# A change to a kernel

A Trainium2 kernel in raw Bass. Each change is traced through the code before it is run; then its result is given, and at the end why.

## The inputs

From the reference program:

~~~python
kernel_name = 'mk_macaron_d2_jaxref_r8_f7df9a'
~~~

The reference program's inputs, by name, type and shape:

~~~text
L0_attn_x: float32 [2, 1024, 256]
L0_attn_ln1_g: float32 [256]
L0_attn_ln1_b: float32 [256]
L0_attn_ln2_g: float32 [256]
L0_attn_ln2_b: float32 [256]
L0_attn_tm_decay: float32 [256]
L0_attn_tm_first: float32 [256]
L0_attn_tm_mk: float32 [1, 1, 256]
L0_attn_tm_mv: float32 [1, 1, 256]
L0_attn_tm_mr: float32 [1, 1, 256]
L0_attn_Wk: float32 [256, 256]
L0_attn_Wv: float32 [256, 256]
L0_attn_Wr: float32 [256, 256]
L0_attn_Wo: float32 [256, 256]
L0_attn_cm_mk: float32 [1, 1, 256]
L0_attn_cm_mr: float32 [1, 1, 256]
L0_attn_Wkey: float32 [1024, 256]
L0_attn_Wval: float32 [256, 1024]
L0_attn_Wcr: float32 [256, 256]
L0_ffn_gate_w: float32 [256, 8]
L0_ffn_w_gate: float32 [8, 256, 176]
L0_ffn_w_up: float32 [8, 256, 176]
L0_ffn_w_down: float32 [8, 176, 256]
L0_ffn_sw_gate: float32 [256, 352]
L0_ffn_sw_up: float32 [256, 352]
L0_ffn_sw_down: float32 [352, 256]
L1_attn_W_in: float32 [768, 256]
L1_attn_b_in: float32 [768]
L1_attn_W_out: float32 [256, 256]
L1_attn_b_out: float32 [256]
L1_ffn_gate_w: float32 [256, 32]
L1_ffn_wg: float32 [32, 256, 96]
L1_ffn_wu: float32 [32, 256, 96]
L1_ffn_wd: float32 [32, 96, 256]
L1_ffn_sg: float32 [256, 192]
L1_ffn_su: float32 [256, 192]
L1_ffn_sd: float32 [192, 256]
~~~

## The kernel

This version passes the check below. Parts that the changes do not touch are left out, as marked.

~~~python
import math
from contextlib import ExitStack
import concourse.bass as bass
from concourse import mybir
F32 = mybir.dt.float32
F32R = mybir.dt.float32r
I32 = mybir.dt.int32
ACT = mybir.ActivationFunctionType
ALU = mybir.AluOpType
AX = mybir.AxisListType
P = 128
D = 256
KD = D // P
BATCH, SEQ = 2, 1024
NTOK = BATCH * SEQ
BT = 512
NB = NTOK // BT
NT = BT // P
TT = NTOK // P
ST = SEQ // P
# ... lines 21 to 28 left out
        self.E, self.K, self.H, self.parts = experts, top, width, parts
# ... lines 30 to 35 left out
        self.NG = NT * top
        self.early = [min(self.PAIRS, (top * (t + 1) + experts) // 2) for t in range(TT)]
LY = [Layer(8, 2, 176, 2), Layer(32, 6, 96, 1)]
LAYER = [LY[0], LY[0], LY[1], LY[1]]
PAIR0 = [0, LY[0].PAIRS, 2 * LY[0].PAIRS, 2 * LY[0].PAIRS + LY[1].PAIRS]
GATHER0 = [0, NB * LY[0].NG, 2 * NB * LY[0].NG, 2 * NB * LY[0].NG + NB * LY[1].NG]
SH0, SH1 = 3, 2
CW0 = 3 * D
H1 = LY[1].H
EWS = 4 * H1 + D
HID = 8
SQW = KD * D
# ... lines 48 to 55 left out
        self.i, self.kind, self.f, self.b, self.c, self.bank, self.group = i, kind, f, b, c, bank, group
        self.first, self.last = c == 0, c == n - 1
        self.prods = prods
        self.H = H1 if kind == "s1" else P
def chunk_table():
    table, runs, group, prods = [], {}, [0], [0]
    def add(key, kind, f, b, n, banks):
        first = len(table)
# ... lines 64 to 82 left out
CH, RUN = chunk_table()
# ... lines 84 to 89 left out
def program(nc, x_in, w0s, w0e, wsq, wa0, w1, wsh1, win, wout, gate0, gate1, vecs, rope, bcol, brow, ident_in, tri_in, cvec_in, xd, yd, out):
    place = [32 * -(-nc.sbuf_base // 32)]
    def sb(name, shape, dt, at=None):
        size = 4
        for n in shape[1:]:
            size *= n
        if at is None:
            at = place[0]
            place[0] += 32 * -(-size // 32)
        return nc.alloc_sbuf_tensor_at(name, shape, dt, offset=at)
    def area(at):
        upto = [at]
        def inside(name, shape, dt):
            n = 4 * math.prod(shape[1:])
            at = upto[0]
            upto[0] += 32 * -(-n // 32)
            return sb(name, shape, dt, at)
        return inside, upto
    with ExitStack() as ctx:
# ... lines 109 to 112 left out
        ones = one[:, 0:1].broadcast_to([P, P])
# ... lines 114 to 116 left out
        graw = [sb("graw0", [P, KD, 8], F32), sb("graw1", [P, KD, 32], F32)]
# ... lines 118 to 124 left out
        mask = sb("mask", [P, NT, 32], F32R)
# ... lines 126 to 145 left out
        XT = sb("XT", [P, TT, D], F32)
        xnt = sb("xnt", [P, TT, D], F32)
# ... lines 148 to 150 left out
        WH = sb("WH", [P, HID * 2 * SQW], F32R)
# ... lines 152 to 155 left out
        tb_at = place[0]
# ... lines 157 to 166 left out
        inside, upto = area(r2_at + NB * 4 * KD * BT * 2)
# ... lines 168 to 170 left out
        inside, upto = area(s_at)
# ... lines 172 to 175 left out
        inside, upto = area(r2_at)
        XA = inside("XA", [P, 2, NT, D], F32)
# ... lines 178 to 185 left out
        XH, XP = {}, {}
        for b in range(NB):
            XH[0, b] = sb(f"XH0_{b}", [P, 2, KD, BT], F32R, r2_at + b * 8192)
            XP[b] = sb(f"XP{b}", [P, KD, BT], F32, r2_at + b * 8192 + 4096)
        inside, upto = area(r1_at)
        OPC = [inside(f"OPC{i}", [P, 2, KD, BT], F32R) for i in range(2)]
        XH[1, 0] = inside("XH1_0", [P, 2, KD, BT], F32R)
        XH[1, 1] = inside("XH1_1", [P, 2, KD, BT], F32R)
        assert upto[0] <= tb_at
        XH[1, 2] = sb("XH1_2", [P, 2, KD, BT], F32R, kw_at)
        XH[1, 3] = sb("XH1_3", [P, 2, KD, BT], F32R, r2_at)
# ... lines 197 to 205 stand in the diff
        COS = inside("COS", [P, SEQ], F32)
        SIN = inside("SIN", [P, SEQ], F32)
        WOUT = inside("WOUT", [P, KD, D], F32)
        WSH = inside("WSH", [P, KD, D], F32)
        BCOL = inside("BCOL", [P, 8], F32)
        BROW = inside("BROW", [P, D], F32)
        XF = inside("XF", [P, 2, KD, BT], F32)
        assert upto[0] <= tb_at
        qt_at = upto[0]
        QT = inside("QT", [P, 2, KD, BT], F32)
        KB = inside("KB", [P, 2, KD, BT], F32)
        SQ = inside("SQ", [P, KD, BT], F32)
        TA = inside("TA", [P, BT], F32)
        TB = inside("TB", [P, BT], F32)
        RN = inside("RN", [P, NT], F32)
        X32 = inside("X32", [P, KD, BT], F32)
        assert upto[0] <= tb_end, (upto[0], tb_end)
        inside, upto = area(r1_at)
# ... lines 224 to 234 stand in the diff
        def halves(ch):
            if ch.kind == "s0":
                at = lambda part, a, n: W0S[:, (2 * ch.c + part) * CW0 + a:(2 * ch.c + part) * CW0 + a + n]
                return ([[at(p, k * P, P) for p in range(2)] for k in range(KD)],
                        [[at(p, D + k * P, P) for p in range(2)] for k in range(KD)],
                        [at(p, 2 * D, D) for p in range(2)])
            if ch.kind == "s1":
                at = lambda part, a, n, h=P: WS1[0:h, (2 * ch.c + part) * EWS + a:(2 * ch.c + part) * EWS + a + n]
# ... lines 243 to 245 left out
            at = lambda part, a, n: WH[:, (2 * ch.c + part) * SQW + a:(2 * ch.c + part) * SQW + a + n]
# ... lines 247 to 252 left out
        def tiles_of(b):
            return slice(b * NT, (b + 1) * NT)
        consts_in, consts_ready, raw_in = sem("consts_in"), sem("consts_ready"), sem("raw_in")
        x_landed = [sem(f"x_landed{b}") for b in range(NB)]
        raw_landed = [sem(f"raw_landed{i}") for i in range(SH0)]
        wa_in, x_split = sem("wa_in"), sem("x_split")
        hi_split, w_ready = sem("hi_split"), sem("w_ready")
        w0e_in, wsq_in, w1_in, sh1_in, att_in = sem("w0e_in"), sem("wsq_in"), sem("w1_in"), sem("sh1_in"), sem("att_in")
# ... lines 261 to 263 left out
        g_used, out_sent, dv = sem("g_used"), sem("out_sent"), sem("dv")
        class NormSems:
            def __init__(self, name):
                self.var, self.inv, self.scale = sem(name + "_var"), sem(name + "_inv"), sem(name + "_scale")
                self.rows, self.turned = sem(name + "_rows"), sem(name + "_turned")
                self.hi, self.lo = sem(name + "_hi"), sem(name + "_lo")
        F_NORM = [NormSems(f"nf{f}") for f in range(4)]
        T1_NORM, T2_NORM, AT_NORM = NormSems("nt1"), NormSems("nt2"), NormSems("nat")
        class RouteSems:
            def __init__(self):
                self.logits = sem("rt_logits")
                self.zed = sem("rt_zed")
                self.score = sem("rt_score")
                self.mask = sem("rt_mask")
# ... lines 278 to 352 left out
        RT, CK, TL, A0, A1 = RouteSems(), ChunkSems(), TileSems(), Mix0Sems(), AttnSems()
        pieces = [(w0s[c], W0S, 2 * c * CW0, CW0) for c in range(SH0)] + [(wa0[h], WH, 2 * h * SQW, SQW) for h in range(HID)]
        SPLIT0, SPLIT1 = SH0, SH0 + HID
# ... lines 356 to 365 left out
        def _(sp):
# ... lines 367 to 378 left out
            rows, left = NTOK, LY[0].ROWS
# ... lines 380 to 387 left out
            def tiles(f, between=None):
                ly = LAYER[f]
                sp.wait_ge(scattered[f], 16 * NB * ly.NG)
                for i in range(ly.PAIRS):
                    q = PAIR0[f] + i
                    if i >= X_RING:
                        sp.wait_ge(TL.turned, q - X_RING + 1)
                    sp.dma_start(xd_in[:, q % X_RING], pairs_of(xd[f // 2])[i]).then_inc(TL.landed[q % X_RING], 16)
                    if between:
                        between(i)
# ... lines 398 to 433 left out
        def _(pool):
            def split(i, raw, dst, start, n):
                nc.gpsimd.tensor_scalar(dst[:, start:start + n], raw, 1.0, 0.0, ALU.mult, ALU.add).then_inc(hi_split, 1)
                pool.wait_ge(hi_split, i + 1)
                nc.gpsimd.tensor_tensor(dst[:, start + n:start + 2 * n], raw, dst[:, start:start + n].bitcast(F32),
                                        ALU.subtract).then_inc(w_ready, 1)
# ... lines 440 to 445 left out
            def inverse(norm, b):
                pool.wait_ge(norm.var, b + 1)
                power(rs[:, 1, tiles_of(b)], rs[:, 0, tiles_of(b)], NT).then_inc(norm.inv, 1)
# ... lines 449 to 452 left out
            def scatter(f, b):
                ly = LAYER[f]
                if b == 0 and f % 2 == 0:
                    pool.wait_ge(filled[f // 2], 16 * (-(-ly.ROWS // NTOK)))
                pool.wait_ge(RT.slots, NB * f + b + 1)
                pool.wait_ge(F_NORM[f].rows, NT * (b + 1))
                for t in range(b * NT, (b + 1) * NT):
                    for k in range(ly.K):
                        nc.gpsimd.indirect_dma_start(xd[f // 2][:, :], bass.IndirectOffsetOnAxis(ap=slot_of[:, t, k:k + 1], axis=0),
                                                     xnt[:, t, :], None).then_inc(scattered[f], 16)
            def gather(f, t):
                ly = LAYER[f]
                sent_upto(pool, PAIR0[f] + ly.early[t])
                for m in range(t * ly.K, (t + 1) * ly.K):
                    _, k, n = gather_of(f, m)
                    if n >= G_RING:
                        pool.wait_ge(g_used, n - G_RING + 1)
                    nc.gpsimd.indirect_dma_start(G[:, n % G_RING, :], None, yd[f // 2][0:ly.early[t] * 2 * P, :],
                                                 bass.IndirectOffsetOnAxis(ap=slot_of[:, t, k:k + 1], axis=0)).then_inc(g_landed[n % G_RING], 16)
# ... lines 472 to 485 left out
            pool.wait_ge(w_ready, SPLIT1)
# ... lines 487 to 489 left out
            def difference(b, which, done):
                nc.gpsimd.tensor_tensor(Dl[:, :, :], Hb[which][:, :, 1:BT + 1], Hb[which][:, :, 0:BT], ALU.subtract).then_inc(done, 1)
            for s in range(STAGES):
# ... lines 493 to 502 left out
                if 0 <= b2 < NB:
# ... lines 504 to 508 left out
                    difference(b2, 1, A0.dl2)
                    pool.wait_ge(T2_NORM.rows, NT * (b2 + 1))
                    pool.wait_ge(A0.xa, b2 + 1)
                    nc.gpsimd.tensor_tensor(XT[:, tiles_of(b2), :], XT[:, tiles_of(b2), :], XA[:, b2 % 2], ALU.add).then_inc(A0.xx, 1)
                if b1 + 1 < NB:
# ... lines 514 to 525 stand in the diff
                if t in (5, 9, 13):
                    inverse(AT_NORM, (t - 5) // 4)
            for b in range(NB):
                scatter(3, b)
            for t in range(TT):
                gather(3, t)
        @block.tensor
        def _(pe):
            mm = nc.tensor.matmul
            def turn(norm, b, src, bank):
                pe.wait_ge(norm.rows, NT * (b + 1))
                for k in range(KD):
                    for a in range(NT):
                        last = nc.tensor.transpose(ps[:, bank + k, a * P:(a + 1) * P], src[:, b * NT + a, k * P:(k + 1) * P], ident[:, :])
                last.then_inc(norm.turned, 1)
            def logits(f, b, bank):
                ly = LAYER[f]
                pe.wait_ge(F_NORM[f].lo, b + 1)
                for a in range(NT):
                    terms = [(x, g, k) for x, g in ((0, 0), (0, 1), (1, 0)) for k in range(KD)]
                    for i, (x, g, k) in enumerate(terms):
# ... lines 547 to 565 stand in the diff
            def gate_up(ch, ahead):
                if ch.kind == "c":
                    if ch.first:
                        pe.wait_ge(w_ready, SPLIT1)
                    pe.wait_ge(T2_NORM.lo, ch.b + 1)
                    x = OPC[ch.b % 2]
                else:
                    if ch.first:
                        pe.wait_ge(w_ready, SPLIT0 if ch.kind == "s0" else SPLIT2)
                    pe.wait_ge(F_NORM[ch.f].lo, ch.b + 1)
                    x = XH[ch.f, ch.b]
                for old in ahead:
                    if old.kind == "c":
                        pe.wait_ge(CK.silu, old.i + 1)
                    else:
                        pe.wait_ge(CK.prod, old.prods)
# ... lines 582 to 588 left out
                last.then_inc(CK.gu, 1)
            def down(ch):
                if ch.first:
                    pe.wait_ge(CK.sum, ch.group)
                    for h in range(2):
                        mm(ps[:, YB + h, :], one[64:P, 0:1].broadcast_to([64, P]), tri[64:P, 0:64].unsqueeze(1).broadcast_to([64, 8, 64]), start=True, stop=False)
                pe.wait_ge(CK.lo, ch.i + 1)
# ... lines 596 to 600 left out
                last.then_inc(CK.down, 1)
# ... lines 602 to 607 left out
            def shared(f, b):
                chunks = RUN["s", f, b][0]
                for i, ch in enumerate(chunks):
                    gate_up(ch, taken_over(ch))
                    if i >= 1:
                        down(chunks[i - 1])
                down(chunks[-1])
# ... lines 615 to 622 left out
            def tiles(f, beside=None):
# ... lines 624 to 628 left out
                def turned(q):
# ... lines 630 to 685 left out
            def first_prepare():
                chunks = [ch for b in range(NB) for ch in RUN["s", 0, b][0]]
                def turned(b):
                    if b:
                        pe.wait_ge(F_NORM[0].hi, b)
                    turn(F_NORM[0], b, xnt, B_BANK)
                def first_logits(b):
                    pe.wait_ge(F_NORM[0].hi, b + 1)
                    if b:
                        pe.wait_ge(RT.zed, b)
                    E = LY[0].E
# ... lines 697 to 700 left out
                    last.then_inc(RT.logits, 1)
                def ranked(b):
                    if b:
                        pe.wait_ge(RT.slots, b)
                    rank(0, b, A_BANK + 1)
                def chunk(k):
                    if k == SH0:
                        pe.wait_ge(RT.zed, NB)
                        pe.wait_ge(RT.slots, NB)
# ... lines 710 to 723 left out
                ranked(2)
                chunk(1)
                ranked(3)
                for k in range(2, len(chunks)):
                    chunk(k)
                    if k == 5:
# ... lines 730 to 752 stand in the diff
                    for k in range(KD):
                        last = mm(ps[:, A_BANK + m, :], square(i, k, m * P, P), src[:, k, :], start=(k == 0), stop=(k == KD - 1))
                last.then_inc(done, 1)
            def to_rows(b, i, src, done, ready, bank):
                pe.wait_ge(ready, b + 1)
                for a in range(NT):
                    for k in range(KD):
                        last = mm(ps[:, bank + a // 2, (a % 2) * D:(a % 2 + 1) * D], src[:, k, a * P:(a + 1) * P], square(i, k, 0, D),
                                  start=(k == 0), stop=(k == KD - 1))
                last.then_inc(done, 1)
            def mixing():
# ... lines 764 to 770 left out
                for s in range(STAGES):
# ... lines 772 to 774 left out
                    for j in range(max(8, len(chunks))):
# ... lines 776 to 790 left out
                        if j == 3 and rr:
                            if t2:
                                pe.wait_ge(A0.aff2, b2 + 1)
                            elif r == NB - 1:
                                pe.wait_ge(RT.mask, NB + NB)
# ... lines 796 to 861 left out
            def logits_of(b):
                pe.wait_ge(F_NORM[3].hi, b + 1)
                E = LY[1].E
# ... lines 865 to 883 left out
            def window():
                n = len(SETS)
                attend(0, 0, 2 * n)
                pe.wait_ge(AT_NORM.hi, 2)
                turn(AT_NORM, 2, xnt, B_BANK)
                project_out(0)
                pe.wait_ge(AT_NORM.hi, 3)
# ... lines 891 to 899 left out
                pe.wait_ge(F_NORM[3].lo, 2)
# ... lines 901 to 905 left out
                pe.wait_ge(AT_NORM.hi, 4)
# ... lines 907 to 913 left out
                pe.wait_ge(RT.slots, NB * 3 + NB)
                expert_row(3, A_BANK)
            pe.wait_ge(consts_in, 48)
            pe.wait_ge(consts_ready, 1)
            first_prepare()
            pe.wait_ge(CK.sum, GROUP["s", 0, 3] + 1)
            tiles(0)
            pe.wait_ge(TL.y, PAIR0[1])
            mixing()
# ... lines 923 to 931 stand in the diff
            pe.wait_ge(CK.sum, GROUP["s", 3, 3] + 1)
            tiles(3)
        @block.scalar
        def _(act):
            fn = nc.scalar.activation
            def std(norm, b):
                act.wait_ge(norm.var, b + 1)
                fn(rs[:, 3, tiles_of(b)], rs[:, 0, tiles_of(b)], ACT.Sqrt).then_inc(norm.inv, 1)
            def rows(norm, b, src):
                act.wait_ge(norm.scale, b + 1)
                for a in range(NT):
                    t = b * NT + a
                    fn(xnt[:, t, :], src[:, a, :], ACT.Identity, bias=rs[:, 2, t:t + 1], scale=rs[:, 1, t:t + 1]).then_inc(norm.rows, 1)
            def high(f, b, bank):
                act.wait_ge(F_NORM[f].turned, b + 1)
                fn(XH[f, b][:, 0], ps[:, bank:bank + 2, :], ACT.Copy).then_inc(F_NORM[f].hi, 1)
            def score(f, b, bank):
                E = LAYER[f].E
                if f < 2:
                    act.wait_ge(RT.zed, NB * f + b + 1)
                    fn(sc[:, tiles_of(b), 0:E], sc[:, tiles_of(b), 0:E], ACT.Exp).then_inc(RT.score, 1)
                else:
                    act.wait_ge(RT.logits, NB * f + b + 1)
                    fn(sc[:, tiles_of(b), 0:E], ps[:, bank, 0:NT * E].rearrange("p (t e) -> p t e", t=NT), ACT.Sigmoid).then_inc(RT.score, 1)
            def silu(ch):
                act.wait_ge(CK.gu, ch.i + 1)
                if ch.i >= 2:
                    act.wait_ge(CK.lo, ch.i - 1)
                fn(S_of[ch.kind][0:ch.H, ch.i % 2, :], ps[0:ch.H, ch.bank, :], ACT.Silu).then_inc(CK.silu, 1)
            def hidden(ch):
                if ch.kind == "c":
                    act.wait_ge(CK.silu, ch.i + 1)
                else:
                    act.wait_ge(CK.prod, ch.prods)
                if ch.i >= 2:
                    act.wait_ge(CK.down, ch.i - 1)
                fn(HL_of[ch.kind][0:ch.H, 0, ch.i % 2, :], S_of[ch.kind][0:ch.H, ch.i % 2, :], ACT.Copy).then_inc(CK.hi, 1)
            def shared(f, b):
                chunks = RUN["s", f, b][0]
                for i, ch in enumerate(chunks):
                    silu(ch)
                    if i:
                        hidden(chunks[i - 1])
                hidden(chunks[-1])
            def first_prepare():
# ... lines 977 to 979 left out
                def plain(b):
                    act.wait_ge(F_NORM[0].turned, b + 1)
                    fn(XP[b][:, :, :], ps[:, B_BANK:B_BANK + 2, :], ACT.Copy).then_inc(F_NORM[0].hi, 1)
                def split_high(b):
                    act.wait_ge(F_NORM[0].hi, b + 1)
                    fn(XH[0, b][:, 0], XP[b][:, :, :], ACT.Copy).then_inc(x_split, 1)
# ... lines 986 to 999 left out
                score(0, 2, A_BANK)
                plain(3)
                split_high(1)
                score(0, 3, A_BANK)
                for k in range(len(chunks)):
                    chunk(k)
                    if k == 1:
                        split_high(2)
# ... lines 1008 to 1031 stand in the diff
                hth = THT if f < 2 else 2
                n_h = 2 * ly.parts * P
                def turned(q):
                    act.wait_ge(TL.turned, q + 1)
                    if q >= 2:
                        act.wait_ge(TL.gu, q - 1)
                    fn(xT[:, q % 2].rearrange("p a k t -> p (a k t)"), ps[:, TX, :], ACT.Copy).then_inc(TL.xT, 1)
                def hturned(q):
# ... lines 1040 to 1042 left out
                    fn(hT[0:ly.part, q % 2].rearrange("p a t -> p (a t)")[:, 0:n_h], ps[0:ly.part, hth, 0:n_h], ACT.Copy).then_inc(TL.hT, 1)
                def gate(q):
                    act.wait_ge(TL.gu, q + 1)
# ... lines 1046 to 1051 left out
                    fn(hid[:, q % 2, :, 0:ly.H], src, ACT.Silu).then_inc(TL.silu, 1)
# ... lines 1053 to 1176 left out
            def plain(b):
                act.wait_ge(F_NORM[3].turned, b + 1)
                if b:
                    act.wait_ge(RT.logits, NB * 3 + b)
                fn(X32[:, :, :], ps[:, B_BANK:B_BANK + 2, :], ACT.Copy).then_inc(F_NORM[3].hi, 1)
            def split_high(b):
                fn(XH[3, b][:, 0], ps[:, B_BANK:B_BANK + 2, :], ACT.Copy).then_inc(RT.zed, 1)
# ... lines 1184 to 1186 left out
            def window():
# ... lines 1188 to 1211 left out
                rows(F_NORM[3], 3, XT[:, tiles_of(3), :])
                score(3, 2, A_BANK + 1)
                plain(3)
                split_high(3)
                score(3, 3, A_BANK + 1)
                for b in range(NB):
                    shared(3, b)
            act.wait_ge(consts_ready, 1)
# ... lines 1220 to 1227 stand in the diff
        @block.vector
        def _(dve):
            tt, ts, stt, copy = nc.vector.tensor_tensor, nc.vector.tensor_scalar, nc.vector.scalar_tensor_tensor, nc.vector.tensor_copy
            class Steps:
                def __init__(self):
# ... lines 1233 to 1248 left out
            def stats(norm, b, src):
                moments(b, src)
                ts(rs[:, 0, tiles_of(b)], mv[:, tiles_of(b), 1], EPS, None, ALU.add).then_inc(norm.var, 1)
            def offsets(norm, b, root=False):
                dve.wait_ge(norm.inv, b + 1)
                if root:
                    st.do(nc.vector.reciprocal(rs[:, 1, tiles_of(b)], rs[:, 3, tiles_of(b)]))
                    st.sync()
                stt(rs[:, 2, tiles_of(b)], mv[:, tiles_of(b), 0], -1.0, rs[:, 1, tiles_of(b)], ALU.mult, ALU.mult).then_inc(norm.scale, 1)
            def lead_stats(b):
                if b:
                    dve.wait_ge(T1_NORM.rows, NT * b)
# ... lines 1261 to 1274 left out
            def low(f, b, bank):
                dve.wait_ge(F_NORM[f].hi, b + 1)
                tt(XH[f, b][:, 1], ps[:, bank:bank + 2, :], XH[f, b][:, 0].bitcast(F32), ALU.subtract).then_inc(F_NORM[f].lo, 1)
            def zed(f, b, bank):
                E = LAYER[f].E
                logit = ps[:, bank, 0:NT * E].rearrange("p (t e) -> p t e", t=NT)
                dve.wait_ge(RT.logits, NB * f + b + 1)
                st.do(nc.vector.tensor_reduce(smax[:, :], logit, AX.X, ALU.max))
                st.sync()
                tt(sc[:, tiles_of(b), 0:E], logit, smax[:, :].unsqueeze(2).broadcast_to([P, NT, E]), ALU.subtract).then_inc(RT.zed, 1)
            def chosen(f, b):
# ... lines 1286 to 1288 left out
                dve.wait_ge(RT.score, NB * f + b + 1)
# ... lines 1290 to 1308 left out
                if b or f:
                    dve.wait_ge(RT.ranked, NB * f + b)
                now, nxt, couple = prefix[b % 2], prefix[(b + 1) % 2], pick[:, 0:2, :]
                f32 = lambda v: v.bitcast(F32)
                if b == 0:
                    st.do(nc.vector.memset(f32(now[:, 0, 0:E]), 0.0))
                st.do(ts(mask[:, :, 0:E], rest[:, :, 0:E], -2.0, None, ALU.is_equal))
                st.sync()
                st.do(tt(now[:, 1, 0:E], f32(now[:, 0, 0:E]), f32(mask[:, 0, 0:E]), ALU.add))
                st.do(tt(couple[:, :, 0:E], f32(mask[:, 0:NT:2, 0:E]), f32(mask[:, 1:NT:2, 0:E]), ALU.add))
                st.sync()
                st.do(tt(now[:, 2, 0:E], f32(now[:, 0, 0:E]), couple[:, 0, 0:E], ALU.add))
                st.do(tt(couple[:, 1, 0:E], couple[:, 0, 0:E], couple[:, 1, 0:E], ALU.add))
# ... lines 1322 to 1328 stand in the diff
                flat = lambda v: v[:, :, :].rearrange("p t e -> p (t e)")[:, 0:n]
                by_tile = lambda v: v.rearrange("p (t e) -> p t e", t=NT)
                more, room, opened, upto = flat(eq[0]), flat(eq[1]), flat(pick), flat(rest)
                at = lambda v, t: v[:, t * E:(t + 1) * E]
# ... lines 1333 to 1339 stand in the diff
                    st.do(nc.vector.memset(pages[:, :], 0.0))
                dve.wait_ge(RT.ranked, NB * f + b + 1)
                st.do(ts(bs, total, 1.0 / P, ROUND, ALU.mult, ALU.add))
                st.sync()
                st.do(ts(now, bs, -ROUND, None, ALU.add))
                st.sync()
                st.do(tt(more, now, old, ALU.subtract))
# ... lines 1347 to 1376 left out
                ts(slot_of[:, tiles_of(b), :], v8[:, tiles_of(b), :], -1.0, BIG, ALU.mult, ALU.add).then_inc(RT.slots, 1)
# ... lines 1378 to 1397 left out
            def experts(f, bank):
                dve.wait_ge(RT.erow, f + 1)
                copy(emap[0:1, 0:LAYER[f].TILES], ps[0:1, bank, 0:LAYER[f].TILES]).then_inc(RT.emap, 1)
            def weights(f, b):
                ly = LAYER[f]
                E, K = ly.E, ly.K
                for k in range(0, K, 2):
                    for i in range(2):
                        st.do(tt(eq[i][:, :, 0:E], val[:, tiles_of(b), 0:E], v8[:, tiles_of(b), k + i:k + i + 1].broadcast_to([P, NT, E]), ALU.is_equal))
                    st.sync()
                    for i in range(2):
                        st.do(tt(eq[i][:, :, 0:E], eq[i][:, :, 0:E], sc[:, tiles_of(b), 0:E], ALU.mult))
                    st.sync()
                    for i in range(2):
                        st.do(nc.vector.tensor_reduce(wt[:, tiles_of(b), k + i], eq[i][:, :, 0:E], AX.X, ALU.add))
                    st.sync()
                stt(wt[:, tiles_of(b), 0:K], wt[:, tiles_of(b), 0:K], 0.5, tot[:, 1, tiles_of(b)].unsqueeze(2).broadcast_to([P, NT, K]),
                    ALU.mult, ALU.mult).then_inc(RT.wt, 1)
            def prod(ch):
                if ch.kind == "c":
                    return
                dve.wait_ge(CK.silu, ch.i + 1)
                rows = S_of[ch.kind][0:ch.H, ch.i % 2, :]
                tt(rows, rows, ps[0:ch.H, ch.bank + 1, :], ALU.mult).then_inc(CK.prod, 1)
            def low_hidden(ch):
                dve.wait_ge(CK.hi, ch.i + 1)
                hl = HL_of[ch.kind]
                tt(hl[0:ch.H, 1, ch.i % 2, :], S_of[ch.kind][0:ch.H, ch.i % 2, :], hl[0:ch.H, 0, ch.i % 2, :].bitcast(F32), ALU.subtract).then_inc(CK.lo, 1)
            def finish(ch):
                rows = XT[:, tiles_of(ch.b), :].rearrange("p a d -> p (a d)")
                sums = ps[:, YB:YB + 2, :].rearrange("p a n -> p (a n)")
                dve.wait_ge(CK.down, ch.i + 1)
                if ch.kind == "c":
# ... lines 1431 to 1435 left out
                    stt(rows, gate, 0.5, rows, ALU.mult, ALU.add).then_inc(CK.sum, 1)
                else:
                    stt(rows, sums, 0.5, rows, ALU.mult, ALU.add).then_inc(CK.sum, 1)
            def shared(f, b):
                chunks = RUN["s", f, b][0]
                for i, ch in enumerate(chunks):
                    prod(ch)
                    if i:
                        low_hidden(chunks[i - 1])
                low_hidden(chunks[-1])
                finish(chunks[-1])
            def gathered(f, m):
                t, k, n = gather_of(f, m)
                if m % LAYER[f].NG == 0:
                    dve.wait_ge(RT.wt, NB * f + t // NT + 1)
                    dve.wait_ge(CK.sum, GROUP["s", f, t // NT] + 1)
                dve.wait_ge(g_landed[n % G_RING], 16 * (n // G_RING + 1))
# ... lines 1453 to 1460 stand in the diff
                q0, q1 = PAIR0[f], PAIR0[f] + ly.PAIRS
                ty = TY if f < 2 else 3
                done = [0]
                def gated(q):
                    dve.wait_ge(TL.silu, q + 1)
                    if f < 2:
                        src = ps[:, TGU:TGU + 2, ly.H:2 * ly.H]
                    else:
                        src = ps[:, TGU, 0:4 * ly.H].rearrange("p (a u h) -> p a u h", a=2, u=2)[:, :, 1, :]
                    tt(hid[:, q % 2, :, 0:ly.H], hid[:, q % 2, :, 0:ly.H], src, ALU.mult).then_inc(TL.hid, 1)
                def rows(q):
                    dve.wait_ge(TL.down, q + 1)
                    if q >= Y_RING:
                        dve.wait_ge(TL.sent[q % Y_RING], 16 * (q // Y_RING))
                    copy(yo[:, q % Y_RING].rearrange("p a d -> p (a d)"), ps[:, ty, :]).then_inc(TL.y, 1)
                for q in range(q0, q1):
                    gated(q)
                    if q > q0:
                        rows(q - 1)
                    if f < 2 and q - q0 < NB:
                        weights(f, q - q0)
                    for _ in range(per_pair):
                        m = done[0]
                        if m < NB * ly.NG and q - q0 >= ly.early[m // ly.K] + after:
                            gathered(f, m)
                            done[0] += 1
                    if beside:
                        beside(q - q0)
                rows(q1 - 1)
                return done[0]
            def first_prepare():
                chunks = [ch for b in range(NB) for ch in RUN["s", 0, b][0]]
                def first_stats(b):
                    dve.wait_ge(x_landed[b], 16)
                    stats(F_NORM[0], b, XT[:, tiles_of(b), :])
                def split_low(b):
                    dve.wait_ge(x_split, b + 1)
                    dve.wait_ge(RT.logits, b + 1)
                    tt(XH[0, b][:, 1], XP[b][:, :, :], XH[0, b][:, 0].bitcast(F32), ALU.subtract).then_inc(F_NORM[0].lo, 1)
# ... lines 1500 to 1529 left out
                for k in range(2, len(chunks)):
                    chunk(k)
                    if k == 3:
                        split_low(2)
                    if k == 6:
                        split_low(3)
                        experts(0, B_BANK)
                low_hidden(chunks[-1])
# ... lines 1538 to 1566 stand in the diff
                return last
            def mixing():
                stream, summed = [], []
                def finished(lag):
                    while len(summed) > lag:
# ... lines 1572 to 1574 left out
                dve.wait_ge(w_ready, SPLIT1)
                lead_stats(0)
                lead_offsets(0)
                for s in range(STAGES):
# ... lines 1579 to 1581 left out
                    for j in range(max(8, len(chunks))):
# ... lines 1583 to 1601 left out
                        if j == 2 and nn:
                            dve.wait_ge(CK.sum, GROUP["c", n] + 1)
# ... lines 1604 to 1637 left out
                        if j == 7 and t1:
                            rows = XA[:, b1 % 2].rearrange("p a d -> p (a d)")
# ... lines 1640 to 1686 left out
            def added(s, h):
                rows = XT[:, s * ST + 2 * h:s * ST + 2 * h + 2, :].rearrange("p t d -> p (t d)")
# ... lines 1689 to 1696 left out
            def first_turns(i):
                NG = LY[1].NG
# ... lines 1699 to 1709 left out
            def window(first):
                f = 3
                NG = LY[1].NG
# ... lines 1713 to 1787 left out
            for l in range(2):
                st.do(tt(gsplit[l][:, 1], graw[l][:, :, :], gsplit[l][:, 0].bitcast(F32), ALU.subtract))
            copy(tri[:, :], val[:, 2:6, :].rearrange("p a e -> p (a e)")).then_inc(consts_ready, 1)
            dve.wait_ge(consts_in, 48)
            first_prepare()
            m = tiles(0, 2, 3)
# ... lines 1794 to 1803 stand in the diff
            gathered_all(3, m)
def by_k(w):
    return w.reshape(KD, P, -1).transpose(1, 0, 2).reshape(P, -1)
def padded(w, axis, n):
    import numpy as np
# ... lines 1809 to 1811 left out
def expert_table(gate, up, down, ly):
    import numpy as np
    E, H = ly.E, ly.H
    gu = np.concatenate([gate, up], axis=2).reshape(E, KD, P, 2 * H).transpose(0, 2, 1, 3).reshape(E, P, KD * 2 * H)
    d = padded(down.reshape(E, ly.parts, ly.part, D).transpose(0, 2, 1, 3).reshape(E, ly.part, ly.parts * D), 1, P)
    return np.concatenate([gu, d], axis=2)
def kernel(**inputs):
# ... lines 1819 to 1833 left out
    half = lambda w, c: by_k(w[:, c * H1:(c + 1) * H1])
# ... lines 1835 to 1839 left out
    first, second = np.arange(P), P + np.arange(P)
# ... lines 1841 to 1847 left out
    half = D // 2
# ... lines 1849 to 1868 left out
~~~

## The check

Each version is built for the chip and then run in the instruction-level simulator with its race detector on. The run must end, and the outputs must be finite and agree with the reference within bounds. A version can fail by a data race, a semaphore race, a deadlock, NaN or inf, wrong values, a read of memory that it has not written, or a refusal by the build. The simulator fills memory that was never written with NaN and refuses most reads of bytes that still belong to an earlier tile.

## Change 1, to the kernel above

~~~diff
--- before.py
+++ after.py
@@ -197,9 +197,9 @@
         inside, upto = area(w_at)
         WE = inside("WE", [P, LY[1].E * LY[1].EW], F32)
         WS1 = inside("WS1", [P, SH1 * 2 * EWS], F32R)
+        ring_at = upto[0]
         ring = [inside(f"XHr{i}", [P, 2, KD, BT], F32R) for i in range(2)]
-        for b in range(NB):
-            XH[2, b] = ring[b % 2]
+        X2 = [sb(f"X2_{b}", [P, KD, BT], F32, ring_at + b * KD * BT * 4) for b in range(NB)]
         assert upto[0] <= r1_at
         inside, upto = area(r1_at)
         WIN = inside("WIN", [P, KD, 4 * D], F32)
@@ -224,11 +224,16 @@
         S1 = inside("S1", [P, 2, BT], F32)
         HL1 = inside("HL1", [P, 2, 2, BT], F32R)
         stage1 = inside("stage1", [P, SH1, EWS], F32)
+        early_ring = [inside(f"XHe{i}", [P, 2, KD, BT], F32R) for i in range(2)]
+        for b in range(NB):
+            XH[2, b] = early_ring[b % 2]
+        assert upto[0] <= tb_at
         XH[3, 0], XH[3, 1] = ring
         XH[3, 2] = sb("XH3_2", [P, 2, KD, BT], F32R, qt_at - 2 * KD * BT * 4)
         XH[3, 3] = sb("XH3_3", [P, 2, KD, BT], F32R, qt_at)
         ps = ctx.enter_context(nc.psum_tensor("ps", [P, 8, BT], F32))
         YB, A_BANK, B_BANK = 0, 4, 6
+        ROUTE, TURN2 = 4, 5
         TX, TGU, THT, TY = 0, 1, 3, 7
         S_of = {"s0": S0, "c": S0, "s1": S1}
         HL_of = {"s0": HL0, "c": HL0, "s1": HL1}
@@ -514,12 +519,14 @@
                     inverse_lead(b1 + 1)
                 if 0 <= r < NB:
                     scatter(1, r)
-            for t in range(TT):
+            for t in range(3 * NT):
                 gather(1, t)
-            for c in range(SH1):
-                pool.wait_ge(sh1_in, 16 * SH1)
-                split(SPLIT1 + c, stage1[:, c, :], WS1, 2 * c * EWS, EWS)
-            for b in range(NB):
+                if t in (4, 8):
+                    inverse(F_NORM[2], t // 4 - 1)
+            scatter(2, 0)
+            for t in range(3 * NT, TT):
+                gather(1, t)
+            for b in range(1, NB):
                 scatter(2, b)
             for t in range(TT):
                 gather(2, t)
@@ -547,19 +554,20 @@
                         last = mm(ps[:, bank, a * ly.E:(a + 1) * ly.E], XH[f, b][:, x, k, a * P:(a + 1) * P], gsplit[f // 2][:, g, k, :],
                                   start=(i == 0), stop=(i == len(terms) - 1))
                 last.then_inc(RT.logits, 1)
-            def rank(f, b, bank):
+            def rank(f, b, bank, at=0):
                 E = LAYER[f].E
                 pe.wait_ge(RT.mask, NB * f + b + 1)
                 now, nxt = prefix[b % 2], prefix[(b + 1) % 2]
-                ranks = ps[:, bank, 0:NT * E].rearrange("p (t e) -> p t e", t=NT)
+                n = NT * E
+                ranks = ps[:, bank, at:at + n].rearrange("p (t e) -> p t e", t=NT)
                 mm(ranks, tri[:, :], mask[:, :, 0:E], start=True, stop=False)
                 mm(ranks, ones, now[:, :, 0:E], start=False, stop=True)
                 half = lambda n: half_page[:, :].broadcast_to([P, n])
-                upto = ps[:, bank, NT * E:(2 * NT - 1) * E].rearrange("p (t e) -> p t e", t=NT - 1)
-                mm(upto, ones, now[:, 1:NT, 0:E], start=True, stop=False)
-                mm(ps[:, bank, NT * E:(2 * NT - 1) * E], ones, half((NT - 1) * E), start=False, stop=True)
-                mm(ps[:, bank, (2 * NT - 1) * E:2 * NT * E], ones, nxt[:, 0, 0:E], start=True, stop=False)
-                mm(ps[:, bank, (2 * NT - 1) * E:2 * NT * E], ones, half(E), start=False, stop=True).then_inc(RT.ranked, 1)
+                upto, total = ps[:, bank, at + n:at + 2 * n - E], ps[:, bank, at + 2 * n - E:at + 2 * n]
+                mm(upto.rearrange("p (t e) -> p t e", t=NT - 1), ones, now[:, 1:NT, 0:E], start=True, stop=False)
+                mm(upto, ones, half(n - E), start=False, stop=True)
+                mm(total, ones, nxt[:, 0, 0:E], start=True, stop=False)
+                mm(total, ones, half(E), start=False, stop=True).then_inc(RT.ranked, 1)
             def expert_row(f, bank):
                 pe.wait_ge(RT.ecol, f + 1)
                 mm(ps[0:1, bank, 0:P], ecol[:, 13:14], ident[:, :], start=True, stop=True).then_inc(RT.erow, 1)
@@ -730,23 +738,47 @@
                         expert_row(0, B_BANK)
                 for ch in chunks[-2:]:
                     down(ch)
-            def prepare(f):
-                for p in range(NB + 1):
-                    if p < NB:
-                        if p:
-                            pe.wait_ge(F_NORM[f].lo, p)
-                        turn(F_NORM[f], p, xnt, B_BANK)
-                    if p:
-                        if p >= 2:
-                            pe.wait_ge(RT.slots, NB * f + p - 1)
-                        rank(f, p - 1, A_BANK + 1)
-                    if p < NB:
-                        if p:
-                            pe.wait_ge(RT.mask, NB * f + p)
-                        logits(f, p, A_BANK)
-                    if p:
-                        shared(f, p - 1)
-                expert_row(f, A_BANK)
+            def route_turn(b):
+                if b:
+                    pe.wait_ge(F_NORM[2].hi, b)
+                turn(F_NORM[2], b, xnt, TURN2)
+            def route_logits(b):
+                pe.wait_ge(F_NORM[2].hi, b + 1)
+                E = LY[1].E
+                if b:
+                    pe.wait_ge(RT.score, NB * 2 + b)
+                for a in range(NT):
+                    for k in range(KD):
+                        last = mm(ps[:, ROUTE, a * E:(a + 1) * E], X2[b][:, k, a * P:(a + 1) * P], graw[1][:, k, :], start=(k == 0), stop=(k == KD - 1))
+                last.then_inc(RT.logits, 1)
+            def route_rank(b):
+                if b:
+                    pe.wait_ge(RT.slots, NB * 2 + b)
+                rank(2, b, ROUTE, NT * LY[1].E)
+            def route_beside(i):
+                if i == 14:
+                    route_turn(0)
+                if i == 15:
+                    route_logits(0)
+                if i == 17:
+                    route_rank(0)
+                    route_turn(1)
+                if i == 18:
+                    route_logits(1)
+            def prepare2():
+                route_rank(1)
+                route_turn(2)
+                shared(2, 0)
+                route_logits(2)
+                route_rank(2)
+                shared(2, 1)
+                route_turn(3)
+                route_logits(3)
+                shared(2, 2)
+                route_rank(3)
+                shared(2, 3)
+                pe.wait_ge(RT.slots, NB * 2 + NB)
+                expert_row(2, A_BANK)
             def project(b, i, src, done, ready):
                 pe.wait_ge(ready, b + 1)
                 for m in range(KD):
@@ -923,9 +955,9 @@
             pe.wait_ge(RT.slots, NB + NB)
             expert_row(1, A_BANK)
             pe.wait_ge(CK.sum, GROUP["s", 1, 3] + 1)
-            tiles(1)
+            tiles(1, route_beside)
             pe.wait_ge(TL.y, PAIR0[2])
-            prepare(2)
+            prepare2()
             pe.wait_ge(CK.sum, GROUP["s", 2, 3] + 1)
             tiles(2, first_turns)
             window()
@@ -1008,24 +1040,49 @@
                     if k == 4:
                         split_high(3)
                 hidden(chunks[-1])
-            def prepare(f):
-                if f:
-                    std(F_NORM[f], 0)
-                rows(F_NORM[f], 0, XT[:, tiles_of(0), :])
-                for p in range(NB + 1):
-                    if p < NB:
-                        if f >= 2 and p >= 2:
-                            act.wait_ge(CK.gu, RUN["s", f, p - 2][0][-1].i + 1)
-                            act.wait_ge(RT.logits, NB * f + p - 1)
-                        high(f, p, B_BANK)
-                    if p + 1 < NB:
-                        if f:
-                            std(F_NORM[f], p + 1)
-                        rows(F_NORM[f], p + 1, XT[:, tiles_of(p + 1), :])
-                    if p < NB:
-                        score(f, p, A_BANK)
-                    if p:
-                        shared(f, p - 1)
+            def routed_rows(b):
+                rows(F_NORM[2], b, XT[:, tiles_of(b), :])
+            def route_plain(b):
+                act.wait_ge(F_NORM[2].turned, b + 1)
+                fn(X2[b][:, :, :], ps[:, TURN2:TURN2 + 2, :], ACT.Copy).then_inc(F_NORM[2].hi, 1)
+            def route_split(b):
+                act.wait_ge(F_NORM[2].hi, b + 1)
+                if b >= 2:
+                    act.wait_ge(CK.gu, RUN["s", 2, b - 2][0][-1].i + 1)
+                fn(XH[2, b][:, 0], X2[b][:, :, :], ACT.Copy).then_inc(x_split, 1)
+            def route_beside(i):
+                if i == 12:
+                    routed_rows(0)
+                if i == 14:
+                    route_plain(0)
+                if i == 15:
+                    score(2, 0, ROUTE)
+                if i == 16:
+                    routed_rows(1)
+                if i == 17:
+                    route_plain(1)
+                if i == 18:
+                    score(2, 1, ROUTE)
+            def prepare2():
+                std(F_NORM[2], 2)
+                routed_rows(2)
+                act.wait_ge(sh1_in, 16 * SH1)
+                for c in range(SH1):
+                    fn(WS1[:, 2 * c * EWS:(2 * c + 1) * EWS], stage1[:, c, :], ACT.Copy).then_inc(hi_split, 1)
+                route_split(0)
+                route_plain(2)
+                shared(2, 0)
+                score(2, 2, ROUTE)
+                route_split(1)
+                shared(2, 1)
+                std(F_NORM[2], 3)
+                routed_rows(3)
+                route_plain(3)
+                score(2, 3, ROUTE)
+                route_split(2)
+                shared(2, 2)
+                route_split(3)
+                shared(2, 3)
             def tiles(f, beside=None):
                 ly = LAYER[f]
                 q0, q1 = PAIR0[f], PAIR0[f] + ly.PAIRS
@@ -1220,8 +1277,8 @@
             first_prepare()
             tiles(0)
             mixing()
-            tiles(1)
-            prepare(2)
+            tiles(1, route_beside)
+            prepare2()
             tiles(2, first_turns)
             window()
             tiles(3)
@@ -1322,7 +1379,7 @@
                 st.sync()
                 tt(now[:, 3, 0:E], f32(now[:, 2, 0:E]), f32(mask[:, 2, 0:E]), ALU.add)
                 tt(nxt[:, 0, 0:E], f32(now[:, 0, 0:E]), couple[:, 1, 0:E], ALU.add).then_inc(RT.mask, 1)
-            def slots(f, b, bank):
+            def slots(f, b, bank, start=0):
                 ly = LAYER[f]
                 E = ly.E
                 n = NT * E
@@ -1333,7 +1390,7 @@
                 bs = base[:, 0:n]
                 old, now = need[:, 0:n], need[:, E:n + E]
                 vals = val[:, tiles_of(b), 0:E]
-                rank, total = ps[:, bank, 0:n], ps[:, bank, n:2 * n]
+                rank, total = ps[:, bank, start:start + n], ps[:, bank, start + n:start + 2 * n]
                 if b == 0:
                     st.do(nc.vector.memset(need[:, 0:E], 0.0))
                     st.do(nc.vector.memset(last_of[:, 0:E], 0.0))
@@ -1453,8 +1510,8 @@
                 if k > 0:
                     dve.wait_ge(g_used, n)
                 stt(XT[:, t, :], G[:, n % G_RING, :], wt[:, t, k:k + 1], XT[:, t, :], ALU.mult, ALU.add).then_inc(g_used, 1)
-            def gathered_all(f, first=0):
-                for m in range(first, NB * LAYER[f].NG):
+            def gathered_all(f, first=0, end=None):
+                for m in range(first, NB * LAYER[f].NG if end is None else end):
                     gathered(f, m)
             def tiles(f, per_pair, after, beside=None):
                 ly = LAYER[f]
@@ -1538,29 +1595,55 @@
                 for ch in chunks[-2:]:
                     if ch.last:
                         finish(ch)
-            def prepare(f):
-                stats(F_NORM[f], 0, XT[:, tiles_of(0), :])
-                offsets(F_NORM[f], 0, f > 0)
-                for p in range(NB + 1):
-                    if p < NB:
-                        if p + 1 < NB:
-                            if f == 0:
-                                dve.wait_ge(x_landed[p + 1], 16)
-                            stats(F_NORM[f], p + 1, XT[:, tiles_of(p + 1), :])
-                        low(f, p, B_BANK)
-                    if p:
-                        slots(f, p - 1, A_BANK + 1)
-                    if p + 1 < NB:
-                        offsets(F_NORM[f], p + 1, f > 0)
-                    if p < NB and f < 2:
-                        zed(f, p, A_BANK)
-                    if p:
-                        shared(f, p - 1)
-                    if p < NB:
-                        chosen(f, p)
-                experts(f, A_BANK)
+            def route_stats(b):
+                dve.wait_ge(g_used, GATHER0[1] + (b + 1) * LY[0].NG)
+                stats(F_NORM[2], b, XT[:, tiles_of(b), :])
+            def route_slots(b):
+                slots(2, b, ROUTE, NT * LY[1].E)
+            def route_low(b):
+                dve.wait_ge(x_split, NB + b + 1)
+                tt(XH[2, b][:, 1], X2[b][:, :, :], XH[2, b][:, 0].bitcast(F32), ALU.subtract).then_inc(F_NORM[2].lo, 1)
+            def route_beside(i):
+                if i == 11:
+                    route_stats(0)
+                if i == 12:
+                    offsets(F_NORM[2], 0)
+                if i == 15:
+                    route_stats(1)
+                if i == 16:
+                    offsets(F_NORM[2], 1)
+                    chosen(2, 0)
+                if i == 17:
+                    route_slots(0)
+                if i == 19:
+                    chosen(2, 1)
+            def prepare2(first):
+                route_slots(1)
+                gathered_all(1, first, 3 * LY[0].NG)
+                route_stats(2)
+                offsets(F_NORM[2], 2, True)
+                for c in range(SH1):
+                    at = 2 * c * EWS
+                    dve.wait_ge(hi_split, SPLIT1 + c + 1)
+                    tt(WS1[:, at + EWS:at + 2 * EWS], stage1[:, c, :], WS1[:, at:at + EWS].bitcast(F32), ALU.subtract).then_inc(w_ready, 1)
+                route_low(0)
+                shared(2, 0)
+                chosen(2, 2)
+                route_slots(2)
+                route_low(1)
+                shared(2, 1)
+                gathered_all(1, 3 * LY[0].NG)
+                route_stats(3)
+                offsets(F_NORM[2], 3, True)
+                route_low(2)
+                chosen(2, 3)
+                shared(2, 2)
+                route_slots(3)
+                route_low(3)
+                shared(2, 3)
                 for b in range(NB):
-                    weights(f, b)
+                    weights(2, b)
+                experts(2, A_BANK)
             def mix(dst, which, name):
                 for k in range(KD):
                     last = stt(dst[:, k, :], Dl[:, k, :], col(name, k), Hb[which][:, k, 0:BT], ALU.mult, ALU.add)
@@ -1794,10 +1877,8 @@
             gathered_all(0, m)
             dve.wait_ge(g_used, GATHER0[1])
             mixing()
-            m = tiles(1, 2, 3)
-            gathered_all(1, m)
-            dve.wait_ge(g_used, GATHER0[2])
-            prepare(2)
+            m = tiles(1, 2, 3, route_beside)
+            prepare2(m)
             m = tiles(2, 2, 4, first_turns)
             window(m)
             m = tiles(3, 2, 4)
~~~

### Trace

1. Hunks in order.
- Hunk 1: `XH[2, b]` leaves `ring`; four F32 tiles `X2[b]` of 4096 bytes per partition alias the 16384 bytes of `ring`.
- Hunk 2: `early_ring` (two tiles of 8192 bytes) follows `stage1` in the `r1_at` area and becomes `XH[2, b]`; new banks `ROUTE`=4, `TURN2`=5 and 6.
- Hunk 3: GpSimd gathers tiles 0 to 11, runs `inverse` for blocks 0 and 1, scatters; the `WS1` split leaves it.
- Hunk 4: `rank` gains column offset `at`.
- Hunks 5, 6: TensorE `route_*` beside `tiles(1)`, then `prepare2`.
- Hunks 7, 8: ScalarE likewise, plus the high half of `WS1`, `x_split`, `hi_split`.
- Hunks 9 to 13: VectorE `slots` offset, `gathered_all` end, `route_*`, the low half of `WS1`, `w_ready`; the wait on `g_used` for `GATHER0[2]` is removed.

2. Numbers. NB=4, NT=4, TT=16. Layer 0: E=8, K=2, NG=8, `early[t]` = min(PAIRS, t+5). PAIRS is defined in lines left out; the formula at t=15 gives 20. Layer 1: E=32, so NT*E=128. GATHER0[1]=32.

3. Space. The new `assert upto[0] <= tb_at`: S1 4096 + HL1 8192 + stage1 2*640*4=5120 + 16384 = 33792 bytes. The passing assert on the attention layout of the same area covers WIN 8192 + COS, SIN 8192 + WOUT, WSH 4096 + BCOL 32 + BROW 1024 + XF 8192 = 29728; the OPC layout covers 4*8192 = 32768. The new total is 1024 above the largest printed bound, and the size `tb_at - r1_at` is set in lines left out.

4. Gather counts for `route_stats`. With per_pair 2, after 3, gather m needs i >= m//2+8. m=0,1 at i=8; m=6,7 at i=11; m=14,15 at i=15; m=22,23 at i=19. `route_stats(0)` at i=11 waits `g_used >= 40`, after the eighth gather of the same trip. `route_stats(1)` at i=15 waits 48, after sixteen. With 20 pairs the loop returns 24 and `gathered_all(1, 24, 24)` is empty; `route_stats(2)` waits 56, `route_stats(3)` 64 after the last eight. These replace the removed `GATHER0[2]` wait.

5. GpSimd order. `inverse(.,0)` comes after gather t=4 and waits `var >= 1` (VectorE i=11). Gather t=4 needs 9 pairs sent and a ring slot; VectorE at i=11 needs only tiles 0 to 3. VectorE i=12 consumes tile 4, then `offsets` waits `inv >= 1`. `inverse(.,1)` follows t=8, which needs 13 pairs sent, available before i=15; `offsets(.,1)` at i=16 gets `inv >= 2`. No cycle appears in these lines. `scatter(2, 0)` waits `RT.slots >= 9`, given at i=17, and reads `slot_of[:, 0:4]`, whose layer 1 gathers were consumed by i=11.

6. The `inv` semaphore of `F_NORM[2]`. It is now incremented by GpSimd for b=0,1 and by ScalarE `std` for b=2,3. Can `inv >= 2` be met by ScalarE's increment? `std(.,2)` waits `var >= 3`, produced by `route_stats(2)`, which VectorE issues after its wait `inv >= 2` passed. So the order 1, 2 (GpSimd), 3 (ScalarE) is fixed. `hi_split` passes from GpSimd to ScalarE at 11; VectorE waited `w_ready >= SPLIT1` in `mixing`, upstream of that `var` chain. `x_split` stands at 4 after layer 0, and `route_low(b)` waits 5+b.

7. Banks 5 and 6. `route_turn(b)` waits `hi >= b`, the copy of the former block by `route_plain`. `tiles(1)` uses TX=0, TGU=1,2, THT=3, TY=7 by the printed constants, so 4 to 6 are apart from it. The banks `ch.bank` of the shared chunks of f=2 come from the chunk table, which is left out.

8. Bank 4 holds two things now: logits in columns 0 to 127, ranks in 128 to 383. The Trainium skill, "PSUM — Partial Sum Buffer", states that two engines on the same bank and quadrant collide even at disjoint columns, so the guard must be by bank. The old code kept logits in bank 4 and ranks in bank 5. Accesses per block: TensorE logits write, ScalarE `score` read, TensorE rank write, VectorE `slots` read.

9. Within a block: `score(2,b)` waits `RT.logits >= 9+b`. `rank` waits `RT.mask >= 9+b`, from `chosen`, which waits `RT.score >= 9+b`. `slots` waits `RT.ranked >= 9+b`. That chain orders one block fully. The `start=True` matmuls clear bits of the whole bank, but each group closes before the next opens, and data is kept.

10. Across blocks: is `route_logits(1)` ordered after `route_slots(0)`? `route_logits(1)` at TensorE i=18 waits `F_NORM[2].hi >= 2` and `RT.score >= 9`. `RT.score` 9 comes from ScalarE i=15. `hi` 2 comes from `route_plain(1)` (ScalarE i=17), after `turned >= 2` from `route_turn(1)`, after `rows >= 8` from ScalarE i=16, after `scale >= 2` from VectorE i=16. None of that waits for VectorE's `route_slots(0)` at i=17. `RT.slots` is waited only in `route_rank`, and `route_rank(1)` comes later, in `prepare2`.

11. Could the tile loop order them? On VectorE, trip 17 runs `gated(17)`, `rows(16)`, two gathers, then `route_slots(0)`. The first increments of `TL.hid` or `TL.y` after it are `gated(18)` and `rows(17)` in trip 18. TensorE's loop body is left out. If its trip 18 waits for `hid` of pair 18 or `y` of pair 17 before `beside(18)`, the order holds. The pipelining printed for VectorE, `rows(q - 1)` in trip q, points to a `down` one pair behind, needing only `hid` 17 and `y` 16 or earlier, both issued before the slots. Then TensorE writes bank 4 columns 0 to 127 while VectorE reads `total` at 256 to 383, first in `ts(bs, total, ...)`, just after `RT.ranked >= 9`. No printed line orders the pair; ScalarE's `score(2,1)` read is likewise unordered against it.

12. Block 2 in `prepare2`: `route_logits(2)` follows `shared(2, 0)`, which waits `F_NORM[2].lo >= 1` from `route_low(0)`, issued on VectorE after `route_slots(1)` and several self-waits. Ordered. Block 3: `route_logits(3)` follows `shared(2, 1)`, which waits `lo >= 2` from `route_low(1)`, issued after `route_slots(2)`. Ordered by the in-order queue. `expert_row` waits `RT.slots >= 12`. Only the pairs of steps 10 and 11 lack such a chain.

13. SBUF aliases. `X2[0]` is written at i=14 of `tiles(1)` in the `w_at` area, past `WE` and `WS1`; what layer 0 keeps at that offset is in lines left out. `early_ring` overlays `XH[1, 0]` and `XH[1, 1]`, whose readers finished before `CK.sum` of group s,1,3. `route_split(2)` waits `CK.gu` of block 0's last chunk before reusing `early_ring[0]`; VectorE's read of that high half in `route_low(0)` precedes it through `lo`. `route_logits` uses F32 `X2` with F32 `graw[1]`, matching dtypes, E=32 columns. `route_low` and the `WS1` subtraction take two SBUF inputs from partition 0.

14. Weighing. A build refusal by the assert of step 3 would come first but cannot be formed from the printed sizes. The counts and semaphores close. The one open place is bank 4: `route_logits(1)` writes it with no wait on `RT.slots`, against VectorE's read in `route_slots(0)`. The unseen TensorE loop could close it, but the printed waits do not. The forecast is a PSUM bank race there.

Verdict before the run: it fails with a data race (chance of passing: 40 in 100).

### Result

The version failed with a data race.

~~~text
PsumBankConflict: PSUM bank conflict (core 0): PE WRITE(ps) and the earlier DVE READ(ps) both use PSUM bank 4, partitions 0-31, and nothing orders them: the earlier instruction is DVE instruction #1015 and engine PE is only synchronized with DVE instructions through #1001.
Prior Instruction I-20119 : DVE TensorTensor out=[dt.float32@val_66_set:[[512, 128], [1, 128]]] in=[dt.float32@base_75_set:[[128, 128], [1, 128]], dt.float32@ps_set+2176:[[4096, 128], [1, 128]]] op=AluOpType.subtract  update:S[dv]++1
Current Instruction I-7451 :  PE Matmult wait:S[rt_score]>=9 out=[dt.float32@ps_set+2048:[[4096, 128], [1, 32]]] in=[dt.float32@graw1_55_set:[[64, 128], [1, 32]], dt.float32@X2_1_136_set:[[1024, 128], [1, 128]]] start_tensor_calc=True stop_tensor_calc=False tile_size=(128, 128) tile_position=(0, 0) 
~~~

## Trying a fix

Step 10 found it. PE's Matmult writes ps_set+2048 from X2_1: `route_logits(1)`, guarded only by `rt_score` >= 9. DVE #1015 is the subtract in `route_slots(0)` reading bank 4 at ps_set+2176; PE knows DVE only through #1001. A wait on `RT.slots` must precede the write.

~~~diff
--- before.py
+++ after.py
@@ -748,4 +748,5 @@
                 if b:
                     pe.wait_ge(RT.score, NB * 2 + b)
+                    pe.wait_ge(RT.slots, NB * 2 + b)
                 for a in range(NT):
                     for k in range(KD):
~~~

`route_logits(1)` now waits for `RT.slots` >= 9, so VectorE's reads in `route_slots(0)` end before bank 4 is rewritten, and `score(2,1)` follows through the logits. The rank that VectorE needs is issued at trip 17, before the wait at trip 18, so no cycle shows. Blocks 2 and 3 wait for 10 and 11, whose ranks come earlier. Left-out chunk banks against banks 5 and 6, and the aliases of `X2`, remain the risk. Chance of passing: 71 in 100.

The patched version passed the check.

The run confirms that the wait on `RT.slots` closes the bank 4 conflict; the patched version was not run on a chip. It cures the fault and gives up the overlap of `route_logits(1)` with `route_slots(0)`; blocks 2 and 3 were ordered already. "guarded only by `rt_score` >= 9" is false: `hi` >= 2 is waited too. The subtract's line is left out. The same wait in `route_turn(1)`, one trip earlier, was not run; whether it could deadlock rests on TensorE's left-out tile loop.

## Why change 1 failed

The deciding rule is in the Trainium skill, "PSUM — Partial Sum Buffer": two engines on one bank and quadrant collide even at disjoint columns. A chip would be harmed if the two overlap: an error status and wrong reads (not run). The old `prepare` kept logits in `A_BANK` and ranks in `A_BANK + 1`, so in it only `rank` had to follow VectorE's PSUM reads in `slots`. With both in one bank, the next block's logits must be ordered after those reads as well.

The trace in hindsight. Step 10 decided it: no wait of `route_logits(1)` follows `route_slots(0)`. Its remark that `RT.slots` is waited only in `route_rank` is too wide: TensorE also waits on it before `expert_row` in `prepare2`, and GpSimd in `scatter`. Neither orders this pair. Step 11 guessed at TensorE's left-out tile loop; the message settles that the loop does not order the pair. The `total` read that it named, at columns 256 to 383, is another read of the same call; the message names one at 128 to 255. Its second pair, the `score(2,1)` read against the slots read, is ordered in the patched version through `RT.logits`. Steps 2 and 4 took 20 pairs from a formula, unconfirmed. Steps 3, 7 and 13 rested on left-out lines; the build accepted the space assert, and the patched version passed with the same layouts and banks.

To carry over. When a change packs two PSUM results into different columns of one bank, list every engine's access to that bank and find a wait, or a chain of waits, between each neighbouring pair on different engines, also from block b's last reader to block b+1's first writer. Disjoint columns in the same quadrant give no protection.
